# A change to a kernel

A Trainium2 kernel in raw Bass for eight cores. Each change is traced through the code before it is run; then its result is given, and at the end why.

## The inputs

From the reference program:

~~~python
kernel_name = 'mk_recurrent_d1_jaxref_1024_638c44'
def setup_inputs(seed: int = 0):
    np.random.seed(seed)
    _w = jnp.asarray
    def _L0_attn_setup():
        import jax, jax.numpy as jnp
        import numpy as np
        D_MODEL = 1024
        N_HEADS = 16
        def get_freqs(seq, n_dim):
            inv = 1.0 / 10000.0 ** (jnp.arange(0, n_dim, 2, dtype=jnp.float32) / n_dim)
            pos = jnp.arange(seq, dtype=jnp.float32)
            return pos[:, None] * inv[None, :]
        def rope(x, freq):
            xf = x.astype(jnp.float32)
            x1 = xf[..., 0::2]
            x2 = xf[..., 1::2]
            cos = jnp.cos(freq)[None, :, None, :]
            sin = jnp.sin(freq)[None, :, None, :]
            r1 = x1 * cos - x2 * sin
            r2 = x1 * sin + x2 * cos
            out = jnp.stack([r1, r2], axis=-1).reshape(x.shape)
            return out.astype(x.dtype)
        key = jax.random.key(seed)
        k1, k2, k3, k4, k5 = jax.random.split(key, 5)
        batch, seq = (2, 2048)
        x = jax.random.normal(k1, (batch, seq, D_MODEL), dtype=jnp.float16)
        scale = jnp.float16(0.02)
        qw = jax.random.normal(k2, (D_MODEL, D_MODEL), dtype=jnp.float16) * scale
        kw = jax.random.normal(k3, (D_MODEL, D_MODEL), dtype=jnp.float16) * scale
        vw = jax.random.normal(k4, (D_MODEL, D_MODEL), dtype=jnp.float16) * scale
        ow = jax.random.normal(k5, (D_MODEL, D_MODEL), dtype=jnp.float16) * scale
        return {'x': x, 'qw': qw, 'kw': kw, 'vw': vw, 'ow': ow}
    _L0_attn_in = _L0_attn_setup()
    def _L0_ffn_setup():
        import jax, jax.numpy as jnp
        import numpy as np
        K = 2
        key = jax.random.key(seed)
        k1, k2, k3, k4 = jax.random.split(key, 4)
        B, S, D, E, O = (4, 2048, 1024, 8, 1024)
        x = jax.random.normal(k1, (B, S, D), dtype=jnp.float32)
        Wg = jax.random.normal(k2, (E, D), dtype=jnp.float32) * 0.02
        We = jax.random.normal(k3, (E, O, D), dtype=jnp.float32) * (1.0 / np.sqrt(D))
        be = jax.random.normal(k4, (E, O), dtype=jnp.float32) * 0.01
        return {'x': x, 'Wg': Wg, 'We': We, 'be': be}
    _L0_ffn_in = _L0_ffn_setup()
    _d = {
        "L0_attn_x": _L0_attn_in["x"],
        "L0_attn_qw": _L0_attn_in["qw"],
        "L0_attn_kw": _L0_attn_in["kw"],
        "L0_attn_vw": _L0_attn_in["vw"],
        "L0_attn_ow": _L0_attn_in["ow"],
        "L0_ffn_Wg": _L0_ffn_in["Wg"],
        "L0_ffn_We": _L0_ffn_in["We"],
        "L0_ffn_be": _L0_ffn_in["be"],
    }
    _x0 = _d["L0_attn_x"]
    _d["L0_attn_x"] = jax.random.normal(jax.random.fold_in(jax.random.key(seed), 1), (16, 2048, 1024), dtype=_x0.dtype)
    del _x0
    return _d
~~~

## The kernel

This version passes the check below. Parts that the changes do not touch are left out, as marked.

~~~python
import contextlib
import numpy as np
import concourse.bass as bass
import concourse.mybir as mybir
from concourse.bass_utils import run_bass_kernel_spmd
F32 = mybir.dt.float32
F16 = mybir.dt.float16
I32 = mybir.dt.int32
ALU = mybir.AluOpType
AF = mybir.ActivationFunctionType
AX = mybir.AxisListType
NCORE = 8
D = 1024
S = 2048
NSEQ = 2
T = NSEQ * S
NT = T // 128
NTS = S // 128
NH = 16
HD = 64
NCH = 8
NE = 8
NQG = 4
NG = T // 512
NSLOT = T * 2 // 128 + NE - 1
NROW = NSLOT * 128
EPS16 = float(np.float16(1e-5))
NHP = NH // 2
VP = 192
XG = 4
NGRP = (NSLOT + XG - 1) // XG
SC = 1.0 / 32.0
YR = 8
GA = 5
POOL_ADDS = 28
FRONT_TO = 100
OUT_FROM = 270
RAW = 7
LAST_TILES = 4
MOE_LEAD = 2 * XG
LEAD_PAIRS = 14
LEAD_PART = 0.6
W_LATE = [2 * c + 1 for c in range(NCH)]
LATE_AT = {(i, 0, NCH - 1): x for i, x in enumerate((3, 5, 11, 13, 15))}
MOE_SPLIT = (NSLOT // XG - 1) * XG
QK = [(g, pr) for g in range(GA) for pr in range(8)]
for _lo in (0, 4):
    QK += [(g, pr) for g in range(GA, NG) for pr in range(_lo, _lo + 4)]
USE = [8 * i for i in range(GA)] + [8 * GA + 4 * i for i in range(6)]
USE_OF = [max(u for u in range(len(USE)) if USE[u] <= gp) for gp in range(64)]
USE_LAST = [(USE + [64])[u + 1] - 1 for u in range(len(USE))]
SCATTER = (list(range(8)) + list(range(14, 20)) + list(range(8, 14))
           + list(range(20, NT)))
GATE_ORDER = (0, 1, 2, 4, 5, 6, 3, 7)
TURNS = {}
GATES = {}
def _turn(slot, pos, t, gated=True):
    TURNS.setdefault((slot, pos), []).append((t, gated))
    if gated:
        nxt = (slot, pos + 1) if pos < 15 else (slot + 1, 0)
        GATES.setdefault(nxt, []).append(t)
for _i in range(4):
    _turn(0, 10 + _i, 4 + _i)
# ... lines 64 to 73 left out
SUMS = {(0, 10): 0, (0, 15): 1, (1, 5): 2, (1, 10): 3, (1, 15): 4, (2, 7): 5,
        (2, 11): 6}
SCALE = {(0, 8): (4, 5), (0, 9): (6, 7), (0, 14): (8, 9), (0, 15): (10, 11),
# ... lines 77 to 79 left out
PIECES = {}
# ... lines 81 to 84 left out
STAT_ORDER = (2, 4, 5, 6, 3, 7)
ROOT = {(0, 12): 2, (1, 1): 4, (1, 6): 5, (1, 11): 6, (2, 0): 3, (2, 5): 7}
RC = {t: t + 1 for t in range(4)}
# ... lines 88 to 90 left out
TURN_SEQ = [(t, True) for t in range(4)]
# ... lines 92 to 94 left out
SCALE_SEQ = [0, 1, 2, 3]
# ... lines 96 to 98 left out
SCALED = {t: i + 1 for i, t in enumerate(SCALE_SEQ)}
GATE_SEQ = [t for g in GATE_ORDER for t in range(4 * g, 4 * g + 4)]
def first_col(qg, kc):
    return max(0, kc - 4 * qg) * 128
VISITS = ([(hu, (0, 1, 2, 3)) for hu in range(NHP)]
          + [(hu, (0, 1, 2)) for hu in range(NHP, 2 * NHP)]
          + [(hu, (3,)) for hu in range(NHP, 2 * NHP)])
STEPS = []
UNITS = []
VLAST = []
for _v, (_hu, _qgs) in enumerate(VISITS):
    for _qg in _qgs:
        _u = len(UNITS)
        _n0 = len(STEPS)
        for _kc in range(4 * _qg + 4):
            STEPS.append((_u, _v, _hu, _qg, _kc))
        UNITS.append((_v, _hu, _qg, _n0, len(STEPS) - 1))
    VLAST.append(len(STEPS) - 1)
N = len(STEPS)
NI = N // 2
DIAG = {n: i for i, n in enumerate(
    n for n in range(N) if STEPS[n][4] >= 4 * STEPS[n][3])}
VFIRST = [0] + [n + 1 for n in VLAST[:-1]]
def make_plan():
    front = []
    for t in range(4 * (GA + 1), NT):
        front.append(("tr", (t,)))
    front += [("wm", (0,)), ("wm", (1,))]
    def v_atoms(g):
        return [("v", (t, half, c)) for t in range(4 * g, 4 * g + 4)
                for half in range(2) for c in range(NCH)]
    def qk_atoms(gps):
        return [("qk", (gp, ab, c)) for gp in gps for ab in range(2)
                for c in range(NCH)]
# ... lines 133 to 135 left out
    front += qk_atoms(range(8 * GA + 12, 64))
    front.append(("fdone", 0))
    def m_unit(j, half):
        return [("moe", (j, half, c)) for c in range(NCH)]
    def o_unit(j, half):
        return [("o", (j, half, c)) for c in range(NCH)]
# ... lines 142 to 144 left out
    moe += [m_unit(j, 0) for j in range(MOE_SPLIT, NSLOT)]
    moe.append([("half0", 0)])
    moe += [m_unit(j, 1) for j in range(MOE_SPLIT, NSLOT)]
    moe.append([("begin", 0)])
    outs = [o_unit(j, half) for j in range(NT) for half in range(2)]
    g_units = [("g", (j, half)) for j in range(NT) for half in range(2)]
# ... lines 151 to 156 left out
    def load(n):
        w = 512 - first_col(STEPS[n][3], STEPS[n][4])
        act = 2 * w * 0.00083 + 0.07
        pe = 3 * w * 0.00042 + 0.05
        return act, pe
    act, pe = [], []
    for i in range(NI):
        a0, p0 = load(2 * i)
        a1, p1 = load(2 * i + 1)
        tail = i >= 2 and STEPS[2 * i - 2][0] != STEPS[2 * i - 3][0]
        act.append(a0 + a1 + (1.7 if tail else 0.0))
        pe.append(p0 + p1)
    quota = [0.0] * NI
    def spread(lo_i, hi_i, n):
        lo, hi = 0.0, 20.0
        for _ in range(60):
            lam = (lo + hi) / 2
            got = sum(max(0.0, (lam * act[i] - pe[i]) / 0.216)
                      for i in range(lo_i, hi_i))
            lo, hi = (lam, hi) if got < n else (lo, lam)
        for i in range(lo_i, hi_i):
            quota[i] = max(0.0, (lo * act[i] - pe[i]) / 0.216)
# ... lines 179 to 201 left out
    def try_aload(i):
        nonlocal a_next
        while ("half0" in seen and a_next < NG
               and (a_next < 2 or o_done >= 4 * (a_next - 2) + 3)
               and tb_done >= lastu[a_next]):
            plan.append(("aload", a_next))
            a_at[a_next] = i
            a_next += 1
    def try_gather(i):
        nonlocal y_next
        while ("begin" in seen and y_next < NT
               and (y_next < YR or (o_done >= y_next - YR
                                    and f_next > min(y_next - YR, RAW - 1)))):
            plan.append(("gather", y_next))
            y_ok[y_next] = i + (8 + y_next if y_next < YR else 6)
            y_next += 1
    def put(i, atom):
        nonlocal o_done
        kind, j = atom
        plan.append((kind, j))
        if kind in ("half0", "begin"):
            seen[kind] = i
            try_aload(i)
            try_gather(i)
        if kind == "g" and j[1] == 1:
            gated.append([j[0], 0, i])
        if kind == "o" and j[1:] == (1, NCH - 1):
            o_done = j[0]
            try_aload(i)
            try_gather(i)
    def ready(unit, i):
        if unit[0][0] != "o":
            return True
        j = unit[0][1][0]
        if j // 4 not in a_at or a_at[j // 4] > i - 4:
            return False
        return j < RAW or (f_next >= RAW and zs_at.get(j, i) < i)
    def choose(i):
        nonlocal g_last
        a_g = (len(gated) < 4 and g_units
               and y_ok.get(g_units[0][1][0], i + 1) <= i)
        other = units and ready(units[0], i)
        if a_g and not (g_last and other):
            g_last = True
            return [g_units.pop(0)]
        g_last = False
        return units.pop(0) if other else None
    def act_ops(i, most):
        nonlocal f_next
        done = 0
        for x in list(gated):
            k, stage, at = x
            if stage == 3:
                if at < i:
                    plan.append(("zs", k))
                    zs_at[k] = i
                    gated.remove(x)
            elif at < i or stage > 0:
                while x[1] < 3 and done < most:
                    plan.append(("act", (k, x[1])))
                    x[1], x[2] = x[1] + 1, i
                    done += 1
        if f_next < RAW and zs_at.get(f_next, i) < i and o_done >= f_next:
            plan.append(("fin", f_next))
            f_next += 1
            try_gather(i)
    for i in range(NI + 1):
        if i < NI:
            plan.append(("S", i))
        if due_x is not None:
            plan.append(("tailx", due_x))
            due_x = None
        act_ops(i, 3 if len(gated) > 2 else 2)
        if i < NI:
            credit += quota[i]
        while credit >= 1.0 and (units or open_) and i < NI:
            if not open_:
                open_ = choose(i) or []
                if not open_:
                    break
            atom = open_.pop(0)
            put(i, atom)
            if atom[0] == "fdone":
# ... lines 285 to 288 left out
        if i < NI and 2 * i in DIAG:
            plan.append(("cau", i))
        if i >= 1:
            plan.append(("pv", i - 1))
            n1 = 2 * i - 1
            u, v = STEPS[n1][0], STEPS[n1][1]
            for (d, ub) in [x for x in due_b if x[0] <= i]:
                plan.append(("tailb", ub))
                tb_done = ub
            due_b = [x for x in due_b if x[0] > i]
            try_aload(i)
            if UNITS[u][4] == n1:
                plan.append(("taila", u))
                due_x = u
                due_b.append((i + 2, u))
                if VLAST[v] == n1 and v + 2 < len(VISITS):
                    plan.append(("load", v + 2))
    plan.append(("tailx", due_x))
    for (d, ub) in due_b:
        plan.append(("tailb", ub))
        tb_done = ub
    try_aload(NI)
    k = NI + 1
    while units or open_:
        open_ = open_ or choose(k) or []
        if not open_:
# ... lines 315 to 317 left out
            continue
        put(k, open_.pop(0))
    return plan
def unit_of(kind, j):
    if kind in ("v", "qk", "moe", "o"):
        return (kind, j[0], j[1])
    if kind in ("tr", "wm"):
        return (kind, j[0], 0)
    if kind == "g":
        return (kind, j[0], j[1])
    return None
PLAN = make_plan()
UID = {}
for _kind, _j in PLAN:
    _u = unit_of(_kind, _j)
    if _u is not None and _u not in UID:
        UID[_u] = len(UID)
MOE_N = {}
# ... lines 336 to 338 left out
def bank(*u):
    return UID[u] % 2, UID[u] // 2
def build_nc():
    nc = bass.Bass("TRN2", target_bir_lowering=False)
    x_h = nc.dram_tensor("x_c", [T, D], F16, kind="ExternalInput").ap()
    qw_h = nc.dram_tensor("qw", [D, D], F16, kind="ExternalInput").ap()
    kw_h = nc.dram_tensor("kw", [D, D], F16, kind="ExternalInput").ap()
    vw_h = nc.dram_tensor("vw", [D, D], F16, kind="ExternalInput").ap()
    ow_h = nc.dram_tensor("ow", [D, D], F16, kind="ExternalInput").ap()
    wg_h = nc.dram_tensor("wg", [NE, D], F32, kind="ExternalInput").ap()
    we_h = nc.dram_tensor("we", [16, 128, NE * 512], F32,
                          kind="ExternalInput").ap()
    be_h = nc.dram_tensor("be", [NE, D], F32, kind="ExternalInput").ap()
    rope_h = nc.dram_tensor("c_rope", [4, 128, 1536], F32,
                            kind="ExternalInput").ap()
    tri_h = nc.dram_tensor("c_tri", [128, 128], F16, kind="ExternalInput").ap()
    idn_h = nc.dram_tensor("c_idn", [128, 128], F16, kind="ExternalInput").ap()
    rc_h = nc.dram_tensor("c_rt", [128, 9 + NSLOT], F32,
                          kind="ExternalInput").ap()
    out_h = nc.dram_tensor("out_c", [T, D], F32, kind="ExternalOutput").ap()
    we16 = nc.dram_tensor("we16", [16, 128, NE * 512], F16,
                          kind="Internal").ap()
    q_sp = nc.dram_tensor("q_sp", [NSEQ, 4, 2, 128, S], F16,
                          kind="Internal").ap()
    k_sp = nc.dram_tensor("k_sp", [NSEQ, 4, 2, 128, S], F16,
                          kind="Internal").ap()
    v_sp = nc.dram_tensor("v_sp", [NSEQ, NHP, 128, NTS, VP], F16,
                          kind="Internal").ap()
    at_sp = nc.dram_tensor("at_sp", [NSEQ, D, S], F16, kind="Internal").ap()
    wmT_sp = nc.dram_tensor("wmT_sp", [NE, T], F16, kind="Internal").ap()
    xs_sp = nc.dram_tensor("xs_sp", [NROW, D], F16, kind="Internal").ap()
    y_sp = nc.dram_tensor("y_sp", [NROW, D], F32, kind="Internal").ap()
    ctx = contextlib.ExitStack()
    with ctx:
        sbt = lambda name, shape, dt: ctx.enter_context(
            nc.sbuf_tensor(name, shape, dt))[:]
        AR = sbt("AR", [128, 102400], F16)
        ar0 = nc.sbuf_base - 204800
        def c16(off, cols):
            return AR[:, off // 2:off // 2 + cols]
        def c32(off, cols):
            return AR[:, off // 2:off // 2 + 2 * cols].bitcast(F32)
# ... lines 381 to 420 left out
        aT = [c16(32768 + 8192 * i, 4096) for i in range(2)]
        xt = [c16(106496 + 2048 * i, 1024) for i in range(4)]
        ot = [c32(114688 + 4096 * i, 1024) for i in range(3)]
        wmT2 = c16(139264, T)[0:8, :]
        raw = ([c32(16384 + 4096 * i, 1024) for i in range(4)]
# ... lines 426 to 461 left out
        PA = ctx.enter_context(nc.psum_tensor("PA", [128, 1024], F32))[:]
        PB = ctx.enter_context(nc.psum_tensor("PB", [128, 1024], F32))[:]
        PV2 = ctx.enter_context(nc.psum_tensor("PV2", [128, 1024], F32))[:]
        PC6 = ctx.enter_context(nc.psum_tensor("PC6", [128, 512], F32))[:]
        PC7 = ctx.enter_context(nc.psum_tensor("PC7", [128, 512], F32))[:]
# ... lines 467 to 469 left out
        one = lambda n: ctx.enter_context(nc.semaphore(n))
# ... lines 471 to 493 left out
        sxs, sys_, sy = ring("sxs", 2), ring("sys", 4), ring("sy", YR)
        s_fin = one("s_fin")
        saT, sxt, so = ring("saT", 2), ring("sxt", 4), ring("so", 3)
        s_sc, s_ex, s_cau, s_pv, s_pve = (one("s_sc"), one("s_ex"),
                                          one("s_cau"), one("s_pv"),
                                          one("s_pve"))
        s_ln, s_rb, s_att = one("s_ln"), one("s_rb"), one("s_att")
        s_cmb, s_sig, s_zs, s_ot = (one("s_cmb"), ring("s_sig", 3),
                                    one("s_zs"), one("s_ot"))
        s_mm, s_ev = ring("s_mm", 2), ring("s_ev", 2)
        d3 = lambda a: a.rearrange("q (t e) -> q t e", e=8)
# ... lines 505 to 510 left out
        def xnT_of(t):
            g = t // 4
            b = 2 if g == 6 else (0 if g == 7 else g % 2)
            return xnT[b].rearrange("p (c n) -> p c n", c=NCH)[
                :, :, (t % 4) * 128:(t % 4 + 1) * 128]
        def lhs_of(t, c):
            g = t // 4
            b = 2 if g == 6 else (0 if g == 7 else g % 2)
            return xnT[b][:, c * 512 + (t % 4) * 128:
                          c * 512 + (t % 4 + 1) * 128]
        def rhs_of(g, c):
            b = 2 if g == 6 else (0 if g == 7 else g % 2)
            return xnT[b][:, c * 512:(c + 1) * 512]
        def ev(e, *u):
            b, k = bank(*u)
            e.wait_ge(s_ev[b], k + 1)
        def sync_prog(e):
# ... lines 528 to 569 left out
            for kind, j in PLAN:
# ... lines 571 to 619 left out
                elif kind == "half0":
# ... lines 621 to 624 left out
                    for t in range(4):
                        e.dma_start(xt[t][:, :], x_h[rows(t), :]
                                    ).then_inc(sxt[t], 16)
                elif ((kind == "o" and j[1:] == (1, NCH - 1)
                       and j[0] >= RAW) or kind == "fin"):
                    t = j if kind == "fin" else j[0]
                    e.wait_ge(s_ot, t + 1)
                    e.dma_start(out_h[rows(t), :], ot[t % 3][:, :]
                                ).then_inc(so[t % 3], 16)
                    if t + 4 < NT:
                        e.dma_start(xt[t % 4][:, :], x_h[rows(t + 4), :]
                                    ).then_inc(sxt[t % 4], 16)
            for i in range(3):
                e.wait_ge(so[i], 16 * ((NT - i + 2) // 3))
        def load_x(e, g):
            e.dma_start(
                xn[:, 4 * g * D:4 * (g + 1) * D].rearrange(
                    "p (t d) -> p t d", t=4),
                x_h[512 * g:512 * (g + 1), :].rearrange(
                    "(t p) d -> p t d", p=128)).then_inc(sxg[g], 16)
        def load_tab(e, u):
            if u >= 2:
                e.wait_ge(s_add, USE_LAST[u - 2] + 1)
            e.dma_start(tab[u % 2][:, :], rope_h[QK[USE[u]][0] % 4, :, :]
                        ).then_inc(stab[u % 2], 16)
        def store_v(e, g):
            s, tg = g // 4, g % 4
            e.dma_start(
                v_sp[s, :, :, 4 * tg:4 * tg + 4, :].rearrange(
                    "h p t w -> p h (t w)"),
                vt.rearrange("q (h w) -> q h w", h=NHP)).then_inc(svs, 16)
        def store_qk(e, gp):
            g, pr = QK[gp]
            s, tg, jj = g // 4, g % 4, pr % 4
            sp = q_sp if pr < 4 else k_sp
            e.wait_ge(s_add, gp + 1)
            e.dma_start(
                sp[s, jj, :, :, tg * 512:(tg + 1) * 512
                   ].rearrange("r p n -> p r n"),
                stg[gp % 3].rearrange("p (r n) -> p r n", r=2)
            ).then_inc(sst[gp % 3], 16)
# ... lines 666 to 682 left out
        def load_xs(e, g):
            n = min(XG * 128, NROW - g * XG * 128)
            r0 = g * XG * 128
            e.dma_start(
                xsT[g % 2].rearrange("k (c n) -> k c n", c=NCH)[:, :, 0:n],
                xs_sp[r0:r0 + n, :], transpose=True).then_inc(sxs[g % 2], 16)
        def load_a(e, gi):
            b, s, tg = gi % 2, gi // 4, gi % 4
            last = max(u for u, un in enumerate(UNITS)
                       if un[1] // NHP == s and un[2] == tg)
            for p in range(2):
                e.wait_ge(sat[p], 16 * len(range(p, last + 1, 2)))
            if gi >= 2:
                ev(e, "o", 4 * (gi - 2) + 3, 0)
                ev(e, "o", 4 * (gi - 2) + 3, 1)
            e.dma_start(aT[b].rearrange("k (c q) -> k c q", c=NCH),
                        at_sp[s, :, tg * 512:(tg + 1) * 512].rearrange(
                            "(c k) q -> k c q", k=128)
                        ).then_inc(saT[b], 16)
        def gpsimd_prog(e):
            e.memset(zer[:, :], 0.0).then_inc(s_zer)
            e.memset(vt5[:, :, :, 1, :], 1.0).then_inc(s_von)
            e.wait_ge(s_zer, 1)
            e.dma_start(be16s[0:8, :], be_h[:, :]).then_inc(sbe, 16)
            def pool_add(gp):
                r2 = rot[gp % 2]
                if gp >= 3:
                    e.wait_ge(sst[gp % 3], 16 * (gp // 3))
                e.tensor_add(stg[gp % 3][:, :], r2[:, 0:1024],
                             r2[:, 1024:2048]).then_inc(s_add)
            for gp in range(POOL_ADDS):
                e.wait_ge(s_rope, 2 * gp + 2)
                pool_add(gp)
                if gp == 2:
                    n = NSLOT - 64
                    e.dma_start(
                        xs_sp[64 * 128:NROW, :].rearrange(
                            "(i p) d -> p i d", p=128),
                        zer.unsqueeze(1).broadcast_to([128, n, D])
                    ).then_inc(szf, 16)
                if gp >= 4 and gp % 3 == 1:
                    x = W_LATE[(gp - 4) // 3]
                    e.dma_start(we16[x, :, :], we_h[x, :, :],
                                max_dma_last_dim=4096).then_inc(scast, 16)
            bound = e.to_reg(NROW - 1)
            def zero_tails():
                e.wait_ge(s_zix, 1)
                for x in range(NE):
                    e.indirect_dma_start(
                        out=xs_sp[:, :],
                        out_offset=bass.IndirectOffsetOnAxis(
                            ap=zidx[:, x:x + 1], axis=0),
                        in_=zer[:, :], in_offset=None,
                        bounds_check=bound, oob_is_err=False
                    ).then_inc(szt, 16)
            e.wait_ge(s_pos, 1)
            e.wait_ge(szf, 16)
            for k, t in enumerate(SCATTER):
                for pi in (pos1i, pos2i):
                    e.indirect_dma_start(
                        out=xs_sp[:, :],
                        out_offset=bass.IndirectOffsetOnAxis(
                            ap=pi[:, t:t + 1], axis=0),
                        in_=xtile(t), in_offset=None,
                        bounds_check=bound, oob_is_err=False
                    ).then_inc(ssc[k // 4], 16)
                if k == 7:
                    zero_tails()
            def cast_in(x):
                e.dma_start(wcol[x][:, :], we_h[x, :, :],
                            max_dma_last_dim=4096).then_inc(swe2, 16)
            def gather(t):
                r = t % YR
                if t >= YR:
                    u = t - YR
                    if u < RAW:
                        e.wait_ge(s_fin, u + 1)
                    else:
                        ev(e, "o", u, 0)
                        ev(e, "o", u, 1)
                for pi, yb in ((pos1i, y1b), (pos2i, y2b)):
                    e.indirect_dma_start(
                        out=yb[r][:, :], out_offset=None, in_=y_sp[:, :],
                        in_offset=bass.IndirectOffsetOnAxis(
                            ap=pi[:, t:t + 1], axis=0),
                        bounds_check=bound, oob_is_err=False
                    ).then_inc(sy[r], 16)
            def late_in(x):
                e.dma_start(wcol[x][:, :], we16[x, :, :]).then_inc(swe, 16)
            def residual(t):
                e.wait_ge(sxt[t % 4], 16 * (t // 4 + 1))
                e.tensor_add(ot[t % 3][:, :], ot[t % 3][:, :],
                             xt[t % 4][:, :]).then_inc(s_ot)
            for kind, j in PLAN:
                if kind == "qk" and j[1:] == (1, NCH - 1):
                    gp = j[0]
                    ev(e, "qk", gp, 0)
                    ev(e, "qk", gp, 1)
                    if gp == 8 * GA:
                        e.wait_ge(ssc[5], 128)
                        e.wait_ge(s_tev, len(TURN_SEQ))
                        cast_in(0)
                    elif gp == 8 * GA + 2:
                        e.wait_ge(ssc[6], 128)
                        ev(e, "tr", 26, 0)
                        ev(e, "tr", 27, 0)
                        cast_in(2)
                    elif gp == 8 * GA + 4:
                        e.wait_ge(ssc[7], 128)
                        ev(e, "tr", 30, 0)
                        ev(e, "tr", 31, 0)
                        cast_in(4)
                    elif gp == 8 * GA + 8:
                        ev(e, "v", 31, 0)
                        ev(e, "v", 31, 1)
                        cast_in(6)
                        cast_in(8)
                    elif gp == 8 * GA + 11:
                        e.wait_ge(svs, 16 * NG)
                        cast_in(10)
                        cast_in(12)
                        cast_in(14)
                    elif gp == 8 * GA + 15:
                        e.wait_ge(scast, 128)
                        late_in(7)
                    elif gp == 8 * GA + 19:
                        late_in(9)
                elif kind == "fdone":
                    e.wait_ge(s_add, 64)
                    for i in range(3):
                        e.wait_ge(sst[i], 16 * len(range(i, 64, 3)))
                    late_in(1)
                elif kind == "moe" and j in LATE_AT:
                    ev(e, "moe", j[0], 0)
                    late_in(LATE_AT[j])
                elif kind == "half0":
                    ev(e, "moe", NSLOT - 1, 0)
                    e.dma_start(owS.rearrange("k (c n) -> k c n", c=NCH),
                                ow_h.rearrange("(c k) n -> k c n", k=128)
                                ).then_inc(sow, 16)
                elif kind == "begin":
                    ev(e, "moe", NSLOT - 1, 1)
                    for i in range(4):
                        e.wait_ge(sys_[i], 16 * len(range(i, 2 * NSLOT, 4)))
                elif kind == "aload":
                    load_a(e, j)
                elif kind == "gather":
                    gather(j)
                elif kind == "fin":
                    e.wait_ge(s_fin, j + 1)
                    residual(j)
                elif (kind == "o" and j[1:] == (1, NCH - 1)
                        and j[0] >= RAW):
                    ev(e, "o", j[0], 0)
                    ev(e, "o", j[0], 1)
                    residual(j[0])
        def vector_prog(e):
            e.memset(ones16[:, :], 1.0).then_inc(s_one)
            nb = [0]
            def bn(ins):
                ins.then_inc(s_bn)
                nb[0] += 1
            def tile_stats(t):
                for h in range(2):
                    o = 12 * (t % 4) + 6 * h
                    bn(e.bn_stats(bst[:, o:o + 6],
                                  xtile(t)[:, 512 * h:512 * h + 512]))
            def centre(lo, hi):
                e.wait_ge(s_bn, nb[0])
                for t in range(lo, hi):
                    o = 12 * (t % 4)
                    bn(e.bn_aggr(mv[:, 2 * t:2 * t + 2], bst[:, o:o + 12]))
                e.wait_ge(s_bn, nb[0])
                bn(e.tensor_copy(mvh[:, 2 * lo:2 * hi], mv[:, 2 * lo:2 * hi]))
                e.wait_ge(s_bn, nb[0])
                mk = mvh.rearrange("p (t k) -> p k t", k=2)[:, :, lo:hi]
                bn(e.tensor_scalar(mneg[:, lo:hi], mk[:, 0, :], -1.0, None,
                                   op0=ALU.mult))
                e.tensor_scalar(s16[:, lo:hi], mk[:, 1, :], EPS16, None,
                                op0=ALU.add).then_inc(s_s16)
                e.wait_ge(s_bn, nb[0])
                for t in range(lo, hi):
                    e.tensor_scalar(xtile(t), xtile(t), mneg[:, t:t + 1],
                                    None, op0=ALU.add).then_inc(s_xc)
            def invert(lo, hi):
                e.wait_ge(s_sqr, RC[lo])
                e.reciprocal(rcp[:, lo:hi], r16[:, lo:hi]).then_inc(s_rc)
            def pieces():
                for g in STAT_ORDER:
                    e.wait_ge(sxg[g], 16)
                    for t in range(4 * g, 4 * g + 4):
                        tile_stats(t)
                        yield
                    centre(4 * g, 4 * g + 4)
                    yield
                    invert(4 * g, 4 * g + 4)
            def gate_sum(q):
                g = GATE_ORDER[q]
                e.wait_ge(s_gate, 4 * (q + 1))
                e.tensor_reduce(
                    lgall[:, 32 * g:32 * g + 32].rearrange(
                        "p (t e) -> p t e", e=8),
                    PC7[:, 0:96].rearrange("p (t s e) -> p t e s", t=4, s=3),
                    axis=AX.X, op=ALU.add).then_inc(s_gev)
            def turned_by(gp, ab, PG):
                src = PG.unsqueeze(1).broadcast_to([128, 2, 512])
                tb = tab[USE_OF[gp] % 2].rearrange("p (k n) -> p k n", k=3)
                ro = rot[gp % 2][:, 1024 * ab:1024 * ab + 1024].rearrange(
                    "p (k n) -> p k n", k=2)
                return e.tensor_mul(ro, src, tb[:, 1 - ab:3 - ab, :])
            def new_use(gp):
                u = USE_OF[gp]
                if gp == USE[u]:
                    e.wait_ge(stab[u % 2], 16 * (u // 2 + 1))
                if gp >= 2:
                    e.wait_ge(s_add, gp - 1)
            def rope_add(gp):
                if gp >= 3:
                    e.wait_ge(sst[gp % 3], 16 * (gp // 3))
                if gp == POOL_ADDS:
                    e.wait_ge(s_add, POOL_ADDS)
                e.tensor_add(stg[gp % 3][:, :], rot[gp % 2][:, 0:1024],
                             rot[gp % 2][:, 1024:2048]).then_inc(s_add)
            def rope(gp):
                PG = PA if gp % 2 == 0 else PB
                new_use(gp)
                for ab in range(2):
                    e.wait_ge(s_qk, 2 * gp + ab + 1)
                    turned_by(gp, ab, PG[:, 512 * ab:512 * ab + 512]
                              ).then_inc(s_rope)
                if gp - 1 >= POOL_ADDS:
                    e.wait_ge(s_rope, 2 * gp)
                    rope_add(gp - 1)
# ... lines 916 to 939 left out
            def done(ins):
                ins.then_inc(s_rv)
                nv[0] += 1
# ... lines 943 to 960 left out
            def choose():
                e.wait_ge(s_gev, NG)
                e.wait_ge(srt, 16)
                top(lgall[:, :], oh1, v1a, edt)
                e.wait_ge(s_rv, nv[0])
                done(e.scalar_tensor_tensor(
                    l2a[:, :], oh1, -1e30, lgall[:, :], op0=ALU.mult,
                    op1=ALU.add))
                top(l2a[:, :], oh2, v2a, dent)
                e.wait_ge(s_rv, nv[0])
                e.tensor_sub(dst[:, :], v2a[:, :], v1a[:, :])
                e.tensor_add(msk16[:, :], oh1, oh2).then_inc(s_msk)
# ... lines 973 to 1017 left out
                e.wait_ge(s_rv, nv[0])
                done(e.tensor_scalar(r8[5][:, :], r8[5][:, :], rtc[:, 8:9],
                                     None, op0=ALU.add))
                e.wait_ge(s_rv, nv[0])
                done(e.tensor_tensor(r8[7][:, :], r8[5][:, :], r8[6][:, :],
                                     op=ALU.is_ge))
                e.wait_ge(s_rv, nv[0])
                done(e.scalar_tensor_tensor(
                    r8[7][:, :], r8[7][:, :], 65536.0, r8[5][:, :],
                    op0=ALU.mult, op1=ALU.add))
                e.wait_ge(s_rv, nv[0])
                e.tensor_copy(zidx[:, :], r8[7][:, :]).then_inc(s_zix)
                done(e.tensor_tensor(
                    rte[0:1, :].rearrange("q (i e) -> q i e", e=8),
                    rtc[0:1, 9:9 + NSLOT].unsqueeze(2).broadcast_to(
                        [1, NSLOT, 8]),
                    tend[0:1, :].unsqueeze(1).broadcast_to([1, NSLOT, 8]),
                    op=ALU.is_ge))
                e.wait_ge(s_rv, nv[0])
                done(e.tensor_reduce(
                    rts[0:1, 0:NSLOT],
                    rte[0:1, :].rearrange("q (i e) -> q i e", e=8),
                    axis=AX.X, op=ALU.add))
                e.wait_ge(s_rv, nv[0])
                done(e.tensor_scalar(rts[0:1, 0:NSLOT], rts[0:1, 0:NSLOT],
                                     float(NE - 1), 512.0, op0=ALU.min,
                                     op1=ALU.mult))
                e.wait_ge(s_rv, nv[0])
                e.tensor_copy(eidx[0:1, 0:NSLOT], rts[0:1, 0:NSLOT]
                              ).then_inc(s_route)
            def weigh():
                e.wait_ge(s_edt, 1)
                e.tensor_scalar(dent[:, :], edt[:, :], 1.0, None, op0=ALU.add
                                ).then_inc(s_w)
                e.wait_ge(s_w, 1)
                e.reciprocal(w1t[:, :], dent[:, :]).then_inc(s_w)
                e.wait_ge(s_w, 2)
                e.tensor_mul(w2t[:, :], edt[:, :], w1t[:, :]).then_inc(s_w)
                e.tensor_copy(w116[:, :], w1t[:, :]).then_inc(s_w)
                e.wait_ge(s_w, 4)
                e.tensor_copy(w216[:, :], w2t[:, :]).then_inc(s_w)
                e.tensor_copy(w132[:, :], w116[:, :]).then_inc(s_w)
                e.wait_ge(s_w, 6)
                e.tensor_copy(w232[:, :], w216[:, :]).then_inc(s_w)
                e.tensor_tensor(d3(wm32[:, :]), d3(oh1), bc(w132[:, :]),
                                op=ALU.mult).then_inc(s_w)
                e.wait_ge(s_w, 8)
                e.tensor_tensor(d3(l2a[:, :]), d3(oh2), bc(w232[:, :]),
                                op=ALU.mult).then_inc(s_w)
                e.wait_ge(s_w, 9)
                e.tensor_add(wm16[:, :], wm32[:, :], l2a[:, :]
                             ).then_inc(s_wm)
            stat = pieces()
            for slot in range(GA):
                for p in range(16):
                    if p >= 8:
                        rope(8 * slot + p - 8)
                    if PIECES.get((slot, p)):
                        next(stat, None)
                    if (slot, p) in SUMS:
                        gate_sum(SUMS[(slot, p)])
                    if (slot, p) == (3, 1):
                        gate_sum(7)
                        choose()
                    elif (slot, p) == (3, 7):
                        place()
                    elif (slot, p) == (4, 1):
                        weigh()
            e.wait_ge(s_rope, 16 * GA)
            rope_add(8 * GA - 1)
            e.wait_ge(stri, 16)
            e.tensor_scalar(cap[:, :], tri[:, :], 65504.0, None,
                            op0=ALU.mult).then_inc(s_cap)
            for i in range(2, 4):
                e.wait_ge(ssc[i], 128)
            e.wait_ge(s_cap, 1)
            for kind, j in PLAN:
                if kind == "tr":
                    t = j[0]
                    b, k = bank("tr", t, 0)
                    e.wait_ge(s_mm[b], k + 1)
                    e.tensor_copy(xnT_of(t), (t6, t7)[b].rearrange(
                        "p (c n) -> p c n", c=NCH)).then_inc(s_ev[b])
                elif kind == "v" and j[2] == NCH - 1:
                    t, half = j[0], j[1]
                    b, k = bank("v", t, half)
                    if half == 0 and t % 4 == 0:
                        e.wait_ge(svs, 16 * (t // 4))
                    e.wait_ge(s_mm[b], k + 1)
                    e.tensor_copy(
                        vt5[:, 4 * half:4 * half + 4, t % 4, 0:3:2, :],
                        PCs[b].rearrange("q (h a d) -> q h a d", h=4, a=2)
                    ).then_inc(s_ev[b])
                elif kind == "qk" and j[2] == NCH - 1:
                    gp, ab = j[0], j[1]
                    b, k = bank("qk", gp, ab)
                    if ab == 0:
                        new_use(gp)
                    e.wait_ge(s_mm[b], k + 1)
                    turned_by(gp, ab, PCs[b]).then_inc(s_ev[b])
                    if ab == 1:
                        ev(e, "qk", gp, 0)
                        ev(e, "qk", gp, 1)
                        rope_add(gp)
                elif kind == "wm":
                    hf = j[0]
                    b, k = bank("wm", hf, 0)
                    e.wait_ge(s_mm[b], k + 1)
                    e.tensor_copy(wmTs[:, 128 * hf:128 * hf + 128],
                                  (t6, t7)[b][:, 0:128]).then_inc(s_ev[b])
                elif kind == "taila":
                    ua, last = j % 2, UNITS[j][4]
                    e.wait_ge(s_pv, last + 1)
                    if j >= 2:
                        e.wait_ge(s_att, j - 1)
                    e.tensor_copy(at2[ua][0:64, :], PV2[0:64, 0:512])
                    e.tensor_copy(at2[ua][64:128, :], PV2[64:128, 512:1024]
                                  ).then_inc(s_pve)
                elif kind == "tailb":
                    ua = j % 2
                    e.wait_ge(s_pve, j + 1)
                    e.wait_ge(s_rb, j + 1)
                    if j >= 2:
                        e.wait_ge(sat[ua], 16 * (j // 2))
                    e.tensor_mul(att[ua][:, :], at2[ua][:, :], rb[:, :]
                                 ).then_inc(s_att)
                elif kind == "cau":
                    for n in (2 * j, 2 * j + 1):
                        w0 = first_col(STEPS[n][3], STEPS[n][4])
                        e.wait_ge(s_ex, n + 1)
                        eb = pair(expb[n % 4], w0, w0 + 128)
                        e.tensor_tensor(
                            eb, eb, cap.unsqueeze(1).broadcast_to(
                                [128, 2, 128]), op=ALU.min).then_inc(s_cau)
                elif kind == "moe" and j[2] == NCH - 1:
                    t, half = j[0], j[1]
                    b, k = bank("moe", t, half)
                    n = MOE_N[(t, half)]
                    if n == 0:
                        e.wait_ge(s_add, 64)
                    if n >= 4:
                        e.wait_ge(sys_[n % 4], 16 * (n // 4))
                    e.wait_ge(s_mm[b], k + 1)
                    e.tensor_copy(ysb[n % 4][:, :], PCs[b][:, :]
                                  ).then_inc(s_ev[b])
                elif kind == "g":
                    t, half = j
                    b, k = bank("g", t, half)
                    r = t % YR
                    hs = slice(half * 512, half * 512 + 512)
                    if half == 0:
                        e.wait_ge(sy[r], 32 * (t // YR + 1))
                    e.wait_ge(s_mm[b], k + 1)
                    e.scalar_tensor_tensor(
                        y1b[r][:, hs], y1b[r][:, hs], w132[:, t:t + 1],
                        PCs[b][:, :], op0=ALU.mult, op1=ALU.add
                    ).then_inc(s_ev[b])
                    if half == 1:
                        ev(e, "g", t, 0)
                        ev(e, "g", t, 1)
                        e.scalar_tensor_tensor(
                            y1b[r][:, :], y2b[r][:, :], w232[:, t:t + 1],
                            y1b[r][:, :], op0=ALU.mult, op1=ALU.add
                        ).then_inc(s_cmb)
                elif kind == "zs":
                    r = j % YR
                    e.wait_ge(s_sig[2], j + 1)
                    e.tensor_mul(y1b[r][:, :], y1b[r][:, :], y2b[r][:, :]
                                 ).then_inc(s_zs)
                elif kind == "o" and j[2] == NCH - 1:
                    t, half = j[0], j[1]
                    b, k = bank("o", t, half)
                    hs = slice(half * 512, half * 512 + 512)
                    if t < RAW:
                        e.wait_ge(s_mm[b], k + 1)
                        e.tensor_copy(raw[t][:, hs], PCs[b][:, :]
                                      ).then_inc(s_ev[b])
                        continue
                    if half == 0:
                        e.wait_ge(s_zs, t + 1)
                        e.wait_ge(so[t % 3], 16 * (t // 3))
                    e.wait_ge(s_mm[b], k + 1)
                    e.tensor_mul(ot[t % 3][:, hs], PCs[b][:, :],
                                 y1b[t % YR][:, hs]).then_inc(s_ev[b])
                elif kind == "fin":
                    e.wait_ge(s_zs, j + 1)
                    ev(e, "o", j, 0)
                    ev(e, "o", j, 1)
                    if j >= 3:
                        e.wait_ge(so[j % 3], 16 * (j // 3))
                    e.tensor_mul(ot[j % 3][:, :], raw[j][:, :],
                                 y1b[j][:, :]).then_inc(s_fin)
        def scalar_prog(e):
            XC = {t: i + 1 for i, t in enumerate(
                list(range(8)) + [t for g in STAT_ORDER
                                  for t in range(4 * g, 4 * g + 4)])}
            def root(lo, hi):
                e.wait_ge(s_s16, RC[lo])
                e.activation(r16[:, lo:hi], s16[:, lo:hi], AF.Sqrt
                             ).then_inc(s_sqr)
            def scale(t):
                e.wait_ge(s_xc, XC[t])
                e.wait_ge(s_rc, RC[t])
                e.activation(xtile(t), xtile(t), AF.Copy,
                             scale=rcp[:, t:t + 1]).then_inc(s_xn)
            ti = [0]
            def turned():
                t, gated = TURN_SEQ[ti[0]]
                ti[0] += 1
                e.wait_ge(s_tp, ti[0])
                src = t6.rearrange("p (c n) -> p c n", c=NCH)
                if t < 16 or not gated:
                    e.copy(xnT_of(t), src).then_inc(s_tev)
                else:
                    e.copy(pgb.rearrange("p (c n) -> p c n", c=NCH), src
                           ).then_inc(s_tev)
            def v_out(i):
                g, tt, half = i // 8, (i // 2) % 4, i % 2
                e.wait_ge(s_v, i + 1)
                if i == 0:
                    e.wait_ge(s_von, 1)
                if g >= 1 and i % 8 == 0:
                    e.wait_ge(svs, 16 * g)
                e.copy(vt5[:, 4 * half:4 * half + 4, tt, 0:3:2, :],
                       PV2[:, 512 * half:512 * half + 512].rearrange(
                           "q (h a d) -> q h a d", h=4, a=2)
                       ).then_inc(s_vev)
            e.wait_ge(s_one, 1)
            e.activation(warm[:, :], ones16[:, 0:4], AF.Sqrt)
            root(0, 1)
            scale(0)
            root(1, 2)
            turned()
            scale(1)
            root(2, 3)
            turned()
            v_out(0)
            v_out(1)
            scale(2)
            root(3, 4)
            turned()
            v_out(2)
            v_out(3)
            scale(3)
            turned()
            for i in range(4, 8):
                v_out(i)
            root(4, 8)
            e.wait_ge(s_wgp, 1)
            e.copy(wgT[:, :], t7[:, 0:192]).then_inc(s_wgt)
            for slot in range(GA):
                for p in range(16):
                    if p < 8 and slot > 0:
                        v_out(8 * slot + p)
                    for _ in TURNS.get((slot, p), []):
                        turned()
                    if (slot, p) in ROOT:
                        g = ROOT[(slot, p)]
                        root(4 * g, 4 * g + 4)
                    for t in SCALE.get((slot, p), ()):
                        scale(t)
                    if (slot, p) == (3, 8):
                        e.wait_ge(s_msk, 1)
                        e.activation(edt[:, :], dst[:, :], AF.Exp
                                     ).then_inc(s_edt)
            e.wait_ge(ssc[2], 128)
            for kind, j in PLAN:
                if kind == "S":
                    for n in (2 * j, 2 * j + 1):
                        u, v, hu, qg, kc = STEPS[n]
                        w0 = first_col(qg, kc)
                        PS = PA if n % 2 == 0 else PB
# ... lines 1290 to 1326 left out
        def tensor_prog(e):
            ti = [0]
            turn_no = {}
            def turn():
                t, gated = TURN_SEQ[ti[0]]
                ti[0] += 1
                turn_no[(t, gated)] = ti[0]
                e.wait_ge(s_xn, SCALED[t])
                if ti[0] >= 2:
                    e.wait_ge(s_tev, ti[0] - 1)
                for c in range(NCH):
                    mi = e.transpose(t6[:, c * 128:(c + 1) * 128],
                                     xtile(t)[:, c * 128:(c + 1) * 128],
                                     idn[:, :])
                mi.then_inc(s_tp)
# ... lines 1342 to 1355 left out
            def v_half(t, half):
                if t >= 1:
                    e.wait_ge(s_vev, 2 * t + half - 1)
                for c in range(NCH):
                    mi = e.matmul(
                        PV2[:, 512 * half:512 * half + 512], lhs_of(t, c),
                        vwS[:, c * D + 512 * half:c * D + 512 * half + 512],
                        start=(c == 0), stop=(c == NCH - 1))
                mi.then_inc(s_v)
            def qk_mm(gp, ab, c, out):
                g, pr = QK[gp]
                W = qwS if pr < 4 else kwS
                col = (2 * (pr % 4) + ab) * 128
                return e.matmul(
                    out, W[:, c * D + col:c * D + col + 128], rhs_of(g, c),
                    start=(c == 0), stop=(c == NCH - 1))
# ... lines 1372 to 1393 left out
            for slot in range(GA):
                for p in range(16):
                    if p < 8 and slot > 0:
                        v_half(4 * slot + p // 2, p % 2)
                    elif p >= 8:
# ... lines 1399 to 1404 left out
                        PG = PA if gp % 2 == 0 else PB
# ... lines 1406 to 1435 left out
            def unit(kind, a, half):
                b, k = bank(kind, a, half)
                if k > 0:
                    e.wait_ge(s_ev[b], k)
                elif b == 0:
                    e.wait_ge(s_tev, len(TURN_SEQ))
                else:
                    e.wait_ge(s_zix, 1)
                return b
            reg = rv = None
            for kind, j in PLAN:
                if kind == "S":
# ... lines 1448 to 1452 left out
                    for n in (2 * j, 2 * j + 1):
                        kc = STEPS[n][4]
                        w0 = first_col(qg, kc)
                        PS = PA if n % 2 == 0 else PB
# ... lines 1457 to 1468 left out
                        mi.then_inc(s_sc)
                elif kind == "pv":
                    for n in (2 * j, 2 * j + 1):
                        u, v, hu, qg, kc = STEPS[n]
# ... lines 1473 to 1595 left out
_CACHE = {}
def _constants():
# ... lines 1598 to 1601 left out
    fr = np.tile(inv, 4)[:, None] * pos[None, :]
# ... lines 1603 to 1614 left out
def kernel(L0_attn_x, L0_attn_qw, L0_attn_kw, L0_attn_vw, L0_attn_ow,
# ... lines 1616 to 1625 left out
    def split(w):
        return np.ascontiguousarray(
            w.reshape(D, 4, 4, 32, 2).transpose(0, 1, 4, 2, 3)).reshape(D, D)
# ... lines 1629 to 1634 left out
    for i in range(NCORE):
        in_maps.append({
            "x_c": np.ascontiguousarray(
                x[2 * i:2 * i + 2].reshape(T, D)),
# ... lines 1639 to 1645 left out
    return out.reshape(16, S, D).astype(np.float32, copy=False)
~~~

## The check

Each version is built for the chip and then run in the instruction-level simulator with its race detector on. The run must end, and the outputs must be finite and agree with the reference within bounds. A version can fail by a data race, a semaphore race, a deadlock, NaN or inf, wrong values, a read of memory that it has not written, or a refusal by the build. The simulator fills memory that was never written with NaN and refuses most reads of bytes that still belong to an earlier tile.

## Change 1, to the kernel above

~~~diff
--- before.py
+++ after.py
@@ -769,10 +769,6 @@
                     ).then_inc(sy[r], 16)
             def late_in(x):
                 e.dma_start(wcol[x][:, :], we16[x, :, :]).then_inc(swe, 16)
-            def residual(t):
-                e.wait_ge(sxt[t % 4], 16 * (t // 4 + 1))
-                e.tensor_add(ot[t % 3][:, :], ot[t % 3][:, :],
-                             xt[t % 4][:, :]).then_inc(s_ot)
             for kind, j in PLAN:
                 if kind == "qk" and j[1:] == (1, NCH - 1):
                     gp = j[0]
@@ -828,14 +824,6 @@
                     load_a(e, j)
                 elif kind == "gather":
                     gather(j)
-                elif kind == "fin":
-                    e.wait_ge(s_fin, j + 1)
-                    residual(j)
-                elif (kind == "o" and j[1:] == (1, NCH - 1)
-                        and j[0] >= RAW):
-                    ev(e, "o", j[0], 0)
-                    ev(e, "o", j[0], 1)
-                    residual(j[0])
         def vector_prog(e):
             e.memset(ones16[:, :], 1.0).then_inc(s_one)
             nb = [0]
@@ -1091,7 +1079,17 @@
             for i in range(2, 4):
                 e.wait_ge(ssc[i], 128)
             e.wait_ge(s_cap, 1)
+            def residual(t):
+                if t >= RAW:
+                    ev(e, "o", t, 0)
+                    ev(e, "o", t, 1)
+                e.wait_ge(sxt[t % 4], 16 * (t // 4 + 1))
+                e.tensor_add(ot[t % 3][:, :], ot[t % 3][:, :],
+                             xt[t % 4][:, :]).then_inc(s_ot)
+            owed = []
             for kind, j in PLAN:
+                if owed and kind in ("pv", "zs", "fin", "S"):
+                    residual(owed.pop())
                 if kind == "tr":
                     t = j[0]
                     b, k = bank("tr", t, 0)
@@ -1199,6 +1197,8 @@
                     e.wait_ge(s_mm[b], k + 1)
                     e.tensor_mul(ot[t % 3][:, hs], PCs[b][:, :],
                                  y1b[t % YR][:, hs]).then_inc(s_ev[b])
+                    if half == 1:
+                        owed.append(t)
                 elif kind == "fin":
                     e.wait_ge(s_zs, j + 1)
                     ev(e, "o", j, 0)
@@ -1207,6 +1207,10 @@
                         e.wait_ge(so[j % 3], 16 * (j // 3))
                     e.tensor_mul(ot[j % 3][:, :], raw[j][:, :],
                                  y1b[j][:, :]).then_inc(s_fin)
+                    e.wait_ge(s_fin, j + 1)
+                    residual(j)
+            if owed:
+                residual(owed.pop())
         def scalar_prog(e):
             XC = {t: i + 1 for i, t in enumerate(
                 list(range(8)) + [t for g in STAT_ORDER
~~~

### Trace

1. The diff, hunk by hunk.
   - GpSimd: `residual(t)` is removed. It waited on `sxt[t % 4]`, added `xt` into `ot[t % 3]` and incremented `s_ot`.
   - GpSimd: the `fin` branch (wait on `s_fin`) and the `o` branch for `j[0] >= RAW` (two `ev` waits) are removed.
   - Vector: a `residual` with the same add is defined, with the `ev` waits when `t >= RAW`. A list `owed` is created, and one entry is popped at the top of each `pv`, `zs`, `fin` or `S` item.
   - Vector, `o` branch: `owed.append(t)` after half 1.
   - Vector, `fin` branch: a wait on `s_fin >= j + 1`, then `residual(j)`. After the loop, at most one entry is popped.

2. Operands. `ot` is fp32 `[128, 1024]` in SBUF and `xt` is fp16 `[128, 1024]` in SBUF. Both inputs start at partition 0. GpSimd ran the add before; VectorE reads both dtypes and computes in fp32. Sync writes `xt[t % 4]` by DMA and counts `sxt[t % 4]`. For t = 0 the wait is 16, for t = 7 it is 32 on `sxt[3]`, and for t = 31 it is 128 on `sxt[3]`. Each equals the number of loads into that slot up to t. Legality closes.

3. Same-engine read after write: does the add see the finished `ot`? The Trainium skill warns that VectorE's pipeline drain does not make a same-engine read after write safe. On the raw path, `tensor_mul(...).then_inc(s_fin)` is followed by `e.wait_ge(s_fin, j + 1)`. For `t >= RAW`, `residual` runs `ev(e, "o", t, 0)` and `ev(e, "o", t, 1)`, which wait for both multiplies. Those waits close it.

4. Removed GpSimd waits: does anything else on that queue need them? `gather(t)` with `t >= YR` waits for itself, on `s_fin >= u + 1` when `u < RAW` and otherwise on both `ev` of tile u. These protect `y1b[r]`. `load_a` waits on `ev` for group `gi - 2`. Nothing there leaned on the removed branch.

5. Tiles 0 to 6. `fin` j = 0 multiplies into `ot[0]`, waits on `s_fin >= 1`, adds, and `s_ot` becomes 1. Sync waits for `s_ot >= 1`, stores, and loads tile 4 into `xt[0]`. At j = 3, Vector waits for `so[0] >= 16`, which is the store of tile 0. At j = 6, `so[0] >= 32` needs the store of tile 3. All adds come in order and nothing is owed, so this path closes with `s_ot` = 7.

6. Tiles 7 and up: does `owed` ever hold two? Inside the main loop each i puts an `S` and a `pv` in the plan. One tile of `o` is 16 atoms, so two ends in one iteration need a credit above 16. `quota` for an iteration with `tail` gets 1.7 extra in `act`, so this could happen, but lines 179 to 201, which may alter the quota, are left out. If it did, `owed.pop()` would take t + 1 first. `s_ot` would reach t + 1, and the store of tile t would start before its add. That is possible, not established.

7. The end of the plan. Tiles 28 to 31 need `aload` 7, since `ready` tests `j // 4 not in a_at`. `try_aload` requires `tb_done >= lastu[a_next]`. For group 7 (s = 1, qg = 3) `load_a` takes the last such unit. `VISITS` ends with `(hu, (3,))` for hu = 8..15, so that unit is the very last of `UNITS`. Its `tailb` comes in the loop over `due_b` after the main loop, so `aload` 7 is placed at `try_aload(NI)`. All of o28, o29, o30 and o31 therefore lie after the last `S` and the last `pv`.

8. What can pop there? Only `zs` remains, since `fin` ends at tile 6. `a_at[7] = NI`, and `ready` needs `a_at <= i - 4`, so o28 waits until k = NI + 4. The loop has an idle branch when `choose` finds nothing; its body is left out (lines 315 to 317). It must advance k for o28 ever to become ready. Gathers 28 to 31 are allowed once `o_done` is 20 to 23, and their `y_ok` follows by 6. So g28 to g31 and their `zs` can run while o24 to o27 and the idle steps pass.

9. The trip with `zs` 28 to 31 placed before o28. At that k all eight o units satisfy `ready`, and `put` emits them without any `zs` between. Vector then meets:
   - o28 half 1: `owed = [28]`.
   - o29: `owed = [28, 29]`.
   - o30: `owed = [28, 29, 30]`.
   - o31 half 0: `e.wait_ge(so[1], 16 * 10)`.

   The tenth store counted on `so[1]` is tile 28 (1, 4, ..., 28). Sync issues it after `s_ot >= 29`, and `s_ot` is 28, because the add of tile 28 sits in `owed` on the very queue that is blocked. Vector waits for sync and sync waits for Vector.

10. If `zs` 31 falls later, does the list recover? With owed `[28, 29, 30]`, the `zs` item pops 30 and `s_ot` becomes 29. Sync then stores tile 28 without its residual, and o31 gets past its wait. At the end owed is `[28, 29, 31]`, and `if owed: residual(owed.pop())` adds only 31, giving `s_ot` = 30. Sync then waits at tile 30 for 31 for ever. In general, any leftover above one entry leaves `s_ot` below 32.

11. The only escape is a `zs` between every pair of ends from 28 to 31. `zs` k must precede o of tile k, so this needs each tile's `zs` to be held back until the o of the tile before it is out. The gates run ahead of the o units by the 8-deep `YR` ring, and o28 is held back by four k steps while the gates are not. That points against the escape, though the hidden idle lines set the exact order.

12. Weighing. The operands, the read-after-write waits and the raw tiles close. The fault is the one-entry handling of `owed` where the plan has no more `S` or `pv`. The early store through last-in-first-out popping is a possible race before it, depending on hidden quota lines. The stall on `so[1]`, or on `s_ot` at the final tiles, follows from the printed placement of group 7. The forecast is a hang in the last tiles.

Verdict before the run: it deadlocks (chance of passing: 10 in 100).

### Result

The version failed with a data race.

~~~text
RaceCondition: Single-core race (core 0)
READ(AR) without proper synchronization with prior op WRITE(AR) which is DVE instruction #1185, but this READ is only synchronized with DVE instructions through #1184. The current op is SDMA packets on HWDGE queue of SP (qSPDynamicHW) engines 0,1,2,3,4,5,6,7,8,9,10,11,12,13,14,15 (#585 on engine 0).
Prior Instruction I-2844 : DVE TensorTensor out=[dt.float32@AR_set+29696:[[51200, 128], [1, 1024]]] in=[dt.float32@AR_set+29696:[[51200, 128], [1, 1024]], dt.float16@AR_set+56320:[[102400, 128], [1, 1024]]] op=AluOpType.add  update:S[s_ot]++1
Current Instruction I-18625 :  SP DMACopy out=[dt.float32@out_c_set+2490368:[[1024, 128], [1, 1024]]] in=[dt.float32@AR_set+29696:[[51200, 128], [1, 1024]]] queue=qSPDynamicHW mode=Copy oob_is_err=True cce_op=AluOpType.bypass single_packet=False ant_dge_precooked=True  update:S[so1]+=16
~~~

## Trying a fix

Step 6 found it. Output offset 2490368 is row 2432, tile 19; the add uses `ot[1]` and `xt[3]`. DVE #1184 is likely tile 20's add, popped first, giving `s_ot` = 20; #1185 is tile 19's. An "o" item must settle the debt first.

~~~diff
--- before.py
+++ after.py
@@ -1089,5 +1089,5 @@
             owed = []
             for kind, j in PLAN:
-                if owed and kind in ("pv", "zs", "fin", "S"):
+                if owed and kind in ("pv", "zs", "fin", "S", "o"):
                     residual(owed.pop())
                 if kind == "tr":
~~~

The first atom of the next output tile now pops the debt, so `owed` holds at most one entry and the final pop takes tile 31. Adds and `s_ot` counts then follow tile order, which also clears the stall on `so[1]`. The added wait on `sxt` needs only the store of tile t - 4, already released. No space or count changes; the left-out sync lines are the remaining risk. Chance of passing: 91 in 100.

The patched version passed the check.

The pass confirms that settling the debt before the next output tile ends the race; it does not show which pair was owed, and the patched version was not run on a chip. It cures the fault and keeps the add on VectorE. It gives up holding the add back past the next tile's first multiply. "also clears the stall on `so[1]`" names a stall that no run showed; the wait on `sxt` is moved, not "added".

## Why change 1 failed

A wait on a plain count such as `s_ot >= t + 1` names no tile, so it protects the store of tile t only if that tile's add is among the first t + 1 adds. For every store to be protected, the adds must come in tile order. This rule comes from the code and the message. Before the change GpSimd called `residual` at each tile's own item, in order. A chip is exposed too: nothing holds the DMA back, so a tile can leave without its residual, and the reload of its `xt` slot is released early as well.

The trace in hindsight. Step 6 set the mechanism aside as "possible, not established", and step 12 ranked a hang in the last tiles above it.

The trace stopped at "a credit above 16" and did not work out how near the printed lines come to it. After one end, the next tile's end is 16 atoms on when no `g` unit comes between, so 17 atoms in one credit loop then suffice. For a full-width pair with a tail, `act` is 1.84 + 1.7 = 3.54 and `pe` 1.39, so `(lo * act[i] - pe[i]) / 0.216` reaches 17 at `lo` about 1.43, which lies inside the range to 20 that `spread` searches; the factor it settles on depends on lines that are left out. Step 9's own picture, o units with no `zs` between, could also apply to any earlier tiles left over after the last `pv`. Which place produced the pair is not printed.

The hang in steps 9 and 10 was not shown by any run. Its counts are right (ten stores on `so[1]` through tile 28), but its `zs` order is assumed. Step 7 also left out a condition of `try_aload`: group 7 needs `o_done >= 4 * (a_next - 2) + 3`, which is 23, so `aload` 7 at `try_aload(NI)` and step 8's `a_at[7] = NI` are not established. Step 12 was therefore wrong to say that the stall "follows from the printed placement of group 7". The patched version cannot meet it, since at most one entry is owed.

To carry over. When work is deferred through a list and its consumer waits on a plain count such as `s_ot >= t + 1`, check that entries leave in the order the consumer counts and how many can pile up between two drain points.
